# A change to a kernel

A Trainium2 kernel in raw Bass. Each change is traced through the code before it is run; then its result is given, and at the end why.

## The inputs

From the reference program:

~~~python
kernel_name = 'mk_adaln_d2_jaxref_r8_11a483'
~~~

The reference program's inputs, by name, type and shape:

~~~text
L0_attn_inputs: float32 [8, 1024, 128]
L0_attn_Wq: float32 [128, 32]
L0_attn_Wk: float32 [128, 32]
L0_attn_Wvdown: float32 [128, 32]
L0_attn_Wvup: float32 [32, 128]
L0_ffn_Wg: float32 [128, 128]
L0_ffn_bg: float32 [128]
L0_ffn_We: float32 [8, 128, 128]
L0_ffn_be: float32 [8, 128]
L0_c: float32 [8, 128]
L0_wmod: float32 [128, 768]
L1_attn_Wq: float32 [128, 128]
L1_attn_Wk: float32 [128, 128]
L1_attn_Wv: float32 [128, 128]
L1_attn_Wout: float32 [128, 128]
L1_attn_bout: float32 [128]
L1_ffn_W1: float32 [8, 512, 128]
L1_ffn_b1: float32 [8, 512]
L1_ffn_W2: float32 [8, 128, 512]
L1_ffn_b2: float32 [8, 128]
L1_c: float32 [8, 128]
L1_wmod: float32 [128, 768]
~~~

## The kernel

This version passes the check below. Parts that the changes do not touch are left out, as marked.

~~~python
import numpy as np
import concourse.bass as bass
import concourse.mybir as mybir
F32 = mybir.dt.float32
BF16 = mybir.dt.bfloat16
U32 = mybir.dt.uint32
ALU = mybir.AluOpType
ACT = mybir.ActivationFunctionType
AX = mybir.AxisListType
P = 128
B, N, C = 8, 1024, 128
T = N // P
D0 = 32
EXPERTS = 8
HEADS, DH = 16, 8
INTER = 512
KC = INTER // P
BANK = 512
HALVES = N // BANK
QUARTER = BANK // 2
KEPT, LAG, LAG_MOST = 6, 2, 5
# ... lines 22 to 36 left out
VW = DH + 1
COLUMN_TILE = 32
LEAD = 16
PAIRS = B * HEADS // 2
PERIOD = T * HEADS // 2
UNITS = 2 * T
# ... lines 43 to 66 left out
def half_line(half):
    first = 4 * half
# ... lines 69 to 72 left out
    for t in range(first, first + 4):
        out += [(3, ("moe_a", t))] if t > first else []
        out += [(1, ("moe", t))] + ([(1, ("hm", t + 2))] if t < first + 2 else [])
    out += [(1, ("residual", half)), (2, ("stats", 2, half, 0)), (1, ("stats", 2, half, 1)), (1, ("apply", 2, half)), (3, ("channels", 2, half))]
    for w in range(2):
        out += [(2 - w, ("qk1", w, half)), (0, ("parts", w, half))]
    return out + [(1, ("v1", half))]
WEIGHTS_LINE = [(0, ("load_w12",)), (5, ("wout",)), (0, ("w2T",)), (2, ("wff_a",)), (1, ("wff",)), (1, ("x_bias",))]
BACK_LINE = [(0, ("sums_load",)), (6, ("sums",)), (2, ("sums_out",)), (3, ("sums_in",)), (5, ("numerators", 0)), (1, ("numerators", 1)),
# ... lines 82 to 91 stand in the diff
FRONT_FROM, WEIGHTS_FROM, BACK_FROM, LOAD_BEFORE = -200, 90, 132, 11
SWITCH, LIGHT = 0.9, 5.1
def quarters(*stage):
    return [(*stage, half, part) for half in range(2) for part in range(2)]
def lay_out():
    at, filled, busy = {}, set(), {"dve": set(), "act": set()}
# ... lines 98 to 100 left out
        for gap, stage in line:
# ... lines 102 to 116 left out
    for pair in range(HEADS // 2):
# ... lines 118 to 121 left out
    for half in range(HALVES):
# ... lines 123 to 125 left out
ALONE = """
# ... lines 127 to 143 left out
def make_plan():
    first = [(name, *map(int, at)) for name, *at in (words.split() for words in ALONE.split(","))]
    plan, ahead = {}, []
    for (name, n, *more), at in lay_out().items():
        pairs = name in [stage[0] for gap, stage in NM_LINE]
        for b in range(B):
            h, stage = at + 2 * b * PERIOD, (name, b * HEADS // 2 + n if pairs else b, *more)
            if stage in first:
                continue
            if h < -2 * LEAD:
                ahead.append((h, stage))
# ... lines 155 to 161 stand in the diff
        return (len(terms(at[1])) + 3) // 4, True
    if name == "v0":
        return 2, True
    if name == "scores":
        return chunks(at[1])[at[2]][1] / P, True
    if name in ("channels", "channels_b", "transpose_p", "w2T"):
# ... lines 168 to 171 left out
def value_table(plan):
    total = PAIRS * UNITS
    best = {0: (0.0, ())}
    states = []
    for h in range(total + LAG):
        some = [side_work(s) for s in plan.get(h, ())]
        inside, outside = sum(w for w, tiled in some if tiled), sum(w for w, tiled in some if not tiled)
        new = {}
        for left, (cost, at) in best.items():
# ... lines 181 to 187 stand in the diff
                load = inside + outside + 2 * count + SWITCH * ((count > 0 or inside > 0) + (outside > 0))
                sums = cost + max(load, LIGHT) ** 2
                if now not in new or sums < new[now][0]:
                    new[now] = (sums, left, count)
        states.append(new)
        best = {now: (entry[0], ()) for now, entry in new.items()}
    table, now = {}, 0
    for h in range(total + LAG - 1, -1, -1):
        _, left, count = states[h][now]
        table[h], now = count, left
    done = 0
# ... lines 199 to 204 left out
        self.bank, self.filled, self.by, self.emptied, self.before = bank, filled, by, emptied, before
def side_table(first, plan, last):
    table, held, counts, filled = {}, {}, {"act": 0, "dve": 0}, 0
    steps = [s for at in sorted(plan) for s in plan[at]]
    for stages, banks in ((first, 2 * BUFFERS + 1), (steps, 1), (last, 2 * BUFFERS + 1)):
# ... lines 210 to 229 left out
class Engine:
    def __init__(self, e, own):
        self.e, self.own, self.count, self.waited = e, own, 0, {}
    def wait_ge(self, sem, value):
        if value > self.waited.get(sem.name, 0):
            self.waited[sem.name] = value
            self.e.wait_ge(sem, value)
    def tally(self, instruction):
        instruction.then_inc(self.own, 1)
        self.count += 1
        return self.count
SEMAPHORES = """pe_own act_own dve_own pool_own
in_c in_qk in_first in_rest in_x0 in_x1 in_x2 in_x3 be3_in
c_exp c_silu c_transposed cT mod_mm0 mod_mm1 mod gate_mm gate w0_transposed wqkT a0_mm a0 w_transposed wT1 b1T
half_ready two_ones zero_rows low_zero v1_ones pv_zero be_split operands_set ident_bf
side_filled side_act side_dve
up_weights sums0_0 sums0_1 over_sums0_0 over_sums0_1 stats0 stats1 small0 small1 xn0 xn1 stats_attn0 stats_attn1 small_attn0 small_attn1 xn_attn0 xn_attn1 split0_0 split0_1 split1_0 split1_1 later masked nm0 p0 top0 top1 ngmx0 ngmx1 index0 index1 onehot0 onehot1
# ... lines 247 to 253 stand in the diff
    first, plan, last = make_plan()
    values_at = value_table(plan)
    copied_at = {h: units[-1] // UNITS for h, units in values_at.items() if units and units[-1] % UNITS == UNITS - 1}
    side, before_steps = side_table(first, plan, last)
    unit_order, unit_at = unit_table()
    def sb(name, shape, dt=F32):
        return ctx.enter_context(nc.sbuf_tensor(name, shape, dt))
    pv_psum = ctx.enter_context(nc.psum_tensor("pv_psum", [P, BANK], F32))
# ... lines 262 to 265 left out
    ident, tril, iota8 = const_sb[:, 0:P], const_sb[:, P:2 * P], const_sb[:, 2 * P:]
# ... lines 267 to 279 left out
    xs = [sb(f"x{i}", [P, T, C]) for i in range(4)]
# ... lines 281 to 302 left out
    hm = [sb(f"hm{i}", [C, EXPERTS, P]) for i in range(2)]
# ... lines 304 to 306 left out
    v1 = [sb(f"v1_{i}", [P, T, HEADS, VW]) for i in range(2)]
# ... lines 308 to 311 left out
    p0T_first = [p0T[0][:, :, :], p0T[1][:, :, :], spare[:, 2 * (T + 1) * P:3 * (T + 1) * P].rearrange("p (k q) -> p k q", q=P)]
    mx = [sb(f"row_max{i}", [P, 2, T, HALVES]) for i in range(2)]
    nm, nm_r = sb("nm", [P, 2, T]), sb("nm_r", [P, 2, T])
    nm_parts = sb("nm_parts", [P, 2, PARTS, T], BF16)
# ... lines 316 to 321 stand in the diff
    hT_b = sb("hT_b", [C, N])
    st_b, mv_b, sm_b = sb("st_b", [P, T, 6]), sb("mv_b", [P, T, 2]), sb("sm_b", [P, 3, T])
    w1_sb, w2_sb = sb("w1_sb", [P, KC, C]), sb("w2_sb", [C, INTER])
    w2T = sb("w2T", [P, KC, C])
    wmod = [t[:, 0:6 * C].rearrange("p (j c) -> p j c", c=C) for t in (numer, over_sums)]
# ... lines 327 to 332 left out
    wff = sb("wff", [C, 2, C])
    woutb, boutb = sb("woutb", [C, C]), sb("boutb", [P, C])
    products_dram = nc.dram_tensor("products", [2, 2, PRODUCTS, HEADS * DH, N], BF16, kind="Internal").ap()
    masks_dram = nc.dram_tensor("masks_rows", [EXPERTS, N], BF16, kind="Internal").ap()
    attention_dram = nc.dram_tensor("attention", [2, HEADS, VW, N], F32, kind="Internal").ap()
    over_sums_dram = nc.dram_tensor("over_sums_rows", [HEADS, N], F32, kind="Internal").ap()
    def batch_row(b):
        return ident[:, b:b + 1].broadcast_to([P, P])
    def rows(tile):
# ... lines 342 to 344 left out
    def halves(half):
        return slice(4 * half, 4 * half + 4), slice(half * BANK, (half + 1) * BANK)
    def loaded(b):
        return S[f"in_x{b % 4}"], 16 * (b // 4 + 1)
    def operands(g):
# ... lines 350 to 355 stand in the diff
        at = unit_at[kind, n]
        before = unit_order[at - BUFFERS] if at >= BUFFERS else None
        return buffers[at % BUFFERS], before
    def s0_of(b, i):
# ... lines 360 to 368 left out
    def store_parts(queue, b, w, half, some=slice(None)):
        cols = halves(half)[1]
        for r0, r1, part in PART_RUNS[w][some]:
            src = qk1_parts[w][:, part:part + r1 - r0, cols] if w else qk1_parts[w][:, part:part + 1, cols].broadcast_to([P, r1 - r0, BANK])
            dst = products_dram[b % 2, w, r0:r1, :, cols].rearrange("r p n -> p r n")
            queue.dma_start(dst, src).then_inc(S[f"parts{w}"], 16)
    def fetch_operands(queue, g, w):
        b, slot, p0 = g // GROUPS, g % SLOTS, (g % GROUPS) * GROUP
        for of in range(GROUP):
            for hh in range(2):
                head = DH * (2 * (p0 + of) + hh)
                queue.dma_start((q_ops, k_ops)[w][rows_of(hh, K_MAX), slot, of, :],
                                products_dram[b % 2, w, :, head:head + DH, :]).then_inc(S[f"operands{slot}"], 16)
    def rows_of(hh, count):
        return slice(ROW_HALF * hh, ROW_HALF * hh + count)
    def tensor_program():
        e, pe = nc.tensor, Engine(nc.tensor, S["pe_own"])
        def empty(key):
            u = side[key]
            if u.before:
                pe.wait_ge(S["side_" + u.before.by], u.before.emptied)
            return psum[u.bank]
        def emptied(*key):
            u = side[key]
            pe.wait_ge(S["side_" + u.by], u.emptied)
        def tiled(out, weight, moving, start, stop):
            for q in range(0, weight.shape[-1], COLUMN_TILE):
                m = e.matmul(out[q:q + COLUMN_TILE, :], weight[:, q:q + COLUMN_TILE], moving, start=start, stop=stop)
            return m
        def four(v, weight, moving):
            for j in range(4):
                m = tiled(v[:, j * C:(j + 1) * C], weight(j), moving, True, True)
            m.then_inc(S["side_filled"], 1)
# ... lines 402 to 439 left out
            tiled(v, batch_row(b), gate_sb[:, :, :].rearrange("p j c -> p (j c)"), True, True).then_inc(S["side_filled"], 1)
# ... lines 441 to 452 left out
            tiled(v, a0[:, :], hT0[:, halves(half)[1]], True, True).then_inc(S["side_filled"], 1)
# ... lines 454 to 465 left out
            tiled(v[:, 0:w], g0[:, i * P:(i + 1) * P], hT0[:, at:at + w], True, True).then_inc(S["side_filled"], 1)
# ... lines 467 to 499 left out
        def moe_a(b, t):
# ... lines 501 to 504 left out
            pe.wait_ge(S["hm"], b * T + t + 1)
            for k in range(EXPERTS // 2):
                tiled(o, hm[t % 2][:, k, :], we[:, k, :], False, False)
        def moe(b, t):
# ... lines 509 to 512 left out
        def qk1(b, w, half):
            v = empty(("qk1", b, w, half))
            emptied("channels", b, 2, half)
            tiled(v, wT1[:, w, :], hT_f[:, halves(half)[1]], True, True).then_inc(S["side_filled"], 1)
        def v1_stage(b, half):
# ... lines 518 to 520 left out
        def nm_stage(pair):
            v = empty(("nm", pair)).bitcast(BF16)[0:PARTS * 2 * T, 0:P]
            pe.wait_ge(S["nm_split"], pair + 1)
            pe.wait_ge(S["ident_bf"], 1)
            parts = nm_parts[:, :, :, :].rearrange("p h r i -> p (h r i)")
# ... lines 526 to 529 left out
        def w2T_stage(b):
            v = empty(("w2T", b))
            pe.wait_ge(S["w12_in"], 32 * (b + 1))
# ... lines 533 to 535 left out
        def wff_a(b):
# ... lines 537 to 540 left out
        def wff_stage(b):
            v = psum[side["wff", b].bank][:, 0:2 * C]
            for j in range(KC):
                tiled(v[:, C:2 * C], b1T[:, b * KC + j:b * KC + j + 1].broadcast_to([P, P]), w2T[:, j, :], j == 0, False)
            tiled(v[:, C:2 * C], batch_row(b), b2_sb[:, :], False, True).then_inc(S["side_filled"], 1)
        def wout_mm(b, half):
# ... lines 547 to 553 stand in the diff
            transposes(v, xn_b, half)
        def ffn(b, half):
            v = empty(("ffn", b, half))
            emptied("channels_b", b, half)
            emptied("wff", b)
# ... lines 559 to 565 stand in the diff
                pe.wait_ge(S[before[0] + "_done"], before[1] + 1)
            return buffer
        def max_scores(n):
            pair, i, half = n // (2 * T), n // 2 % T, n % 2
            slot, of = pair // GROUP % SLOTS, pair % GROUP
# ... lines 571 to 585 left out
        def values(n):
            pair, kb, half = n // (2 * T), n // 2 % T, n % 2
            b, hp = divmod(pair, HEADS // 2)
            if n % (2 * T) == 0:
                pe.wait_ge(S["pv_zero"], 1)
                pe.wait_ge(S["pv_copied"], pair)
# ... lines 592 to 621 left out
    def scalar_program():
        e, act = nc.scalar, Engine(nc.scalar, S["act_own"])
        def filled(*key):
            act.wait_ge(S["side_filled"], side[key].filled)
            return psum[side[key].bank]
        def four(v):
            return v.rearrange("p (t c) -> p t c", c=C)
# ... lines 629 to 676 left out
        def times_v(b, i):
            v, rows = filled("times_v", b, i), COLUMN_TILE * min(4, len(terms(i)))
# ... lines 679 to 688 left out
        def exp0(b, i):
# ... lines 690 to 694 left out
            if i % 4 == 3:
                tiles = halves(i // 4)[0]
                act.wait_ge(S["low_zero"], 2)
                e.activation(e0[:, tiles], nm0[:, tiles], ACT.Exp, bias=neg[:, :]).then_inc(S[f"sums0_{i // 4}"], 1)
        def transpose_p(b, i, c):
# ... lines 700 to 703 left out
            e.copy(pT[:, some[0]:some[-1] + 1, :].rearrange("p k q -> p (k q)"), v[:, 0:len(some) * P]).then_inc(S["side_act"], 1)
# ... lines 705 to 711 left out
        def onehotT_stage(b, half):
            v, cols = filled("onehotT", b, half), halves(half)[1]
            if b:
                act.wait_ge(S["side_filled"], side["moe", b - 1, 4 * half + 3].filled)
                act.wait_ge(S[f"masks_out{half}"], 16 * b)
            act.wait_ge(S["zero_rows"], 2)
            e.copy(onehotT[0:PARTS * EXPERTS, cols], v.bitcast(BF16)[0:PARTS * EXPERTS, 0:BANK]).then_inc(S["side_act"], 1)
        def moe(b, t):
# ... lines 720 to 723 left out
        def qk1(b, w, half):
            v, cols = filled("qk1", b, w, half), halves(half)[1]
            act.wait_ge(S[f"parts{w}"], 16 * STORES * b)
# ... lines 727 to 731 left out
            e.copy(qk1_rest(w)[:, cols], v).then_inc(S["side_act"], 1)
        def parts(b, w, half):
# ... lines 734 to 736 left out
        def v1_stage(b, half):
            v = filled("v1", b, half)
            act.wait_ge(S["pv_done"], (b - 1) * 2 * PERIOD)
            e.copy(v1[b % 2][:, halves(half)[0], :, 0:DH], v.rearrange("p (t h d) -> p t h d", t=4, d=DH)).then_inc(S["side_act"], 1)
        def nm_stage(pair):
# ... lines 742 to 744 left out
            e.copy(nm_rows[pair % 2][:, :], v).then_inc(S["side_act"], 1)
        def w2T_stage(b):
            v = filled("w2T", b)
            if b:
                act.wait_ge(S["side_filled"], side["wff", b - 1].filled)
            e.copy(w2T[:, :, :].rearrange("p k c -> p (k c)"), v).then_inc(S["side_act"], 1)
        def channels_b(b, half):
            v = filled("channels_b", b, half)
            if b:
                act.wait_ge(S["side_filled"], side["ffn", b - 1, 1].filled)
            e.activation(hT_b[:, halves(half)[1]], v, ACT.Identity, scale=modT[:, 1, 3, b:b + 1], bias=modT[:, 1, 2, b:b + 1]).then_inc(S["side_act"], 1)
        stages = {"gates": gates_stage, "channels": channels, "g0": g0_stage, "v0": v0_stage, "times_v": times_v, "scores": scores, "exp0": exp0,
                  "transpose_p": transpose_p, "gating": gating, "onehotT": onehotT_stage, "moe": moe, "qk1": qk1, "parts": parts, "v1": v1_stage,
                  "nm": nm_stage, "w2T": w2T_stage, "channels_b": channels_b}
        def exps(n):
            if n >= KEPT:
                act.wait_ge(S["pv_done"], n - KEPT + 1)
            act.wait_ge(S["exp_filled"], n + 1)
            act.wait_ge(S["side_filled"], side["times_v", 0, T - 1].filled)
            e.activation(p_sb[n % KEPT][:, :, :], unit("exp", n)[0][:, :, :], ACT.Exp).then_inc(S["exp_done"], 1)
        def copy_values(pair):
# ... lines 766 to 772 stand in the diff
            if name in stages:
                stages[name](*at)
        for h in range(-2 * LEAD, PAIRS * UNITS + 2):
            if 0 <= h < PAIRS * UNITS:
# ... lines 777 to 785 left out
    def vector_program():
        e, dve = nc.vector, Engine(nc.vector, S["dve_own"])
        def after(instruction):
            dve.wait_ge(dve.own, dve.tally(instruction))
        def filled(*key):
            dve.wait_ge(S["side_filled"], side[key].filled)
            return psum[side[key].bank]
        def four(v):
            return v.rearrange("p (t c) -> p t c", c=C)
# ... lines 795 to 797 left out
        e.memset(low[3 * COLUMN_TILE:P, 1, :], 0.0).then_inc(S["low_zero"], 1)
# ... lines 799 to 810 left out
        def norm_apply(src, xn, sm, half, small, signal):
            dve.wait_ge(*small)
            tiles = halves(half)[0]
# ... lines 814 to 816 left out
        def stats(b, which, half, part):
            if which == 0:
                dve.wait_ge(*loaded(b))
            if which == 1:
                dve.wait_ge(S["side_dve"], side["up", b, half].emptied)
# ... lines 822 to 832 left out
        for half, part in ((0, 0), (0, 1), (1, 0), (1, 1)):
# ... lines 834 to 869 left out
        def parts(b, w, half):
# ... lines 871 to 885 left out
        def up(b, half):
            o, x, tiles = four(filled("up", b, half)), xs[b % 4], halves(half)[0]
# ... lines 888 to 893 left out
        def wg_stage(b, half):
            v = filled("wg", b, half)
            dve.wait_ge(S["side_filled"], side["channels", b, 1, half].filled)
            e.tensor_tensor(xn_f[:, halves(half)[0], :], four(v), bg_rows[:, :].unsqueeze(1).broadcast_to([P, 4, C]), op=ALU.add).then_inc(S["side_dve"], 1)
        def top(b, half, part):
            dve.wait_ge(S["side_dve"], side["wg", b, half].emptied)
            for t in two(half, part):
                m = e.max(top8[:, t, :], xn_f[:, t, :])
            m.then_inc(S[f"top{half}"], 1)
        def index(b, half, part):
            dve.wait_ge(S[f"top{half}"], 2 * b + part + 1)
# ... lines 905 to 907 left out
        def onehot_stage(b, half):
            tiles = halves(half)[0]
# ... lines 910 to 914 left out
            e.tensor_tensor(onehot[:, tiles, :, :], iota8.unsqueeze(1).unsqueeze(1).broadcast_to([P, 4, PARTS, EXPERTS]),
                            eidx_f[:, tiles].unsqueeze(2).unsqueeze(3).broadcast_to([P, 4, PARTS, EXPERTS]), op=ALU.is_equal).then_inc(S[f"onehot{half}"], 1)
        def over_gating(b, half):
            tiles = halves(half)[0]
            dve.wait_ge(S[f"gexp{half}"], b + 1)
            e.reciprocal(gp[:, tiles], gsum[:, tiles]).then_inc(S[f"gp{half}"], 1)
# ... lines 921 to 930 left out
        def hm_stage(b, t):
# ... lines 932 to 935 left out
            if t >= 2:
                dve.wait_ge(S["side_filled"], side["moe", b, t - 2].filled)
            cols = slice(t * P, (t + 1) * P)
            e.tensor_tensor(hm[t % 2][:, :, :], masks[:, :, cols], hT_f[:, cols].unsqueeze(1).broadcast_to([C, EXPERTS, P]),
                            op=ALU.mult).then_inc(S["hm"], 1)
        def residual(b, q):
            if b:
                return
            tiles, x = halves(q)[0], xs[b % 4]
            dve.wait_ge(S["side_act"], side["moe", b, 4 * q + 3].emptied)
            after(e.tensor_tensor(xn_f[:, tiles, :], xn_f[:, tiles, :], gates[b % 3][:, 1, :].unsqueeze(1).broadcast_to([P, 4, C]), op=ALU.mult))
            e.tensor_tensor(x[:, tiles, :], x[:, tiles, :], xn_f[:, tiles, :], op=ALU.add).then_inc(S[f"x2_{q}"], 1)
        def maxima(pair):
            dve.wait_ge(S["max_done"], 2 * T * (pair + 1))
            dve.wait_ge(S["nm_split"], pair)
            e.tensor_reduce(nm[:, :, :], mx[pair % 2][:, :, :, :], axis=AX.X, op=ALU.max, negate=True).then_inc(S["nm"], 1)
        def wff_stage(b):
            v = filled("wff", b)
            dve.wait_ge(S["side_act"], side["gates", b].emptied)
            if b:
                dve.wait_ge(S["side_filled"], side["ffn", b - 1, 1].filled)
                dve.wait_ge(S["x_wff"], b)
            e.tensor_tensor(wff[:, :, :], v[:, 0:2 * C].rearrange("p (j c) -> p j c", c=C),
# ... lines 959 to 978 stand in the diff
                return
            dve.wait_ge(S["side_filled"], side["channels_b", b - 1, half].filled)
# ... lines 981 to 991 stand in the diff
            dve.wait_ge(S["nm"], pair - 1)
            e.tensor_reduce(mx[pair % 2][:, :, i, half], unit("max", n)[0][:, :, :], axis=AX.X, op=ALU.max).then_inc(S["max_done"], 1)
        for name, *at in first:
            if (name, *at) == GATE_AT:
# ... lines 996 to 1009 left out
    def gpsimd_program():
        e, pool = nc.gpsimd, Engine(nc.gpsimd, S["pool_own"])
        def after(instruction):
            pool.wait_ge(pool.own, pool.tally(instruction))
        def norm_small(mv, sm, half, signal):
            tiles = halves(half)[0]
            e.tensor_scalar(sm[:, 0, tiles], mv[:, tiles, 0], -1.0, 0.0, ALU.mult, ALU.add)
            after(e.tensor_scalar(sm[:, 1, tiles], mv[:, tiles, 1], 1.0, EPS, ALU.mult, ALU.add))
            e.tensor_tensor(sm[:, 2, tiles], sm[:, 1, tiles], minus_half[:, tiles], op=ALU.pow).then_inc(signal, 1)
        def norm_apply(src, xn, sm, half, small, signal):
            pool.wait_ge(*small)
            tiles = halves(half)[0]
# ... lines 1022 to 1045 left out
        def gates_stage(b):
# ... lines 1047 to 1050 left out
            e.tensor_tensor(wvub[:, :], wvu[:, :], gates[b % 3][:, 0, :], op=ALU.mult).then_inc(S["up_weights"], 1)
        def sums0(b, half):
            tiles = halves(half)[0]
# ... lines 1054 to 1059 left out
        def parts(b, w, half):
# ... lines 1061 to 1078 left out
        def scores(b, i, c):
# ... lines 1080 to 1084 left out
            if c == len(chunks(i)) - 1:
# ... lines 1086 to 1092 left out
                e.tensor_scalar(rest[:, 0:n], s[:, P:P + n], 0.0, NEG, ALU.is_equal, ALU.mult).then_inc(S["masked"], 1)
        def top(b, half, part):
            if not part:
                return
            tiles = halves(half)[0]
            pool.wait_ge(S[f"top{half}"], 2 * b + 2)
            e.tensor_scalar(ngmx[:, tiles], top8[:, tiles, 0], -1.0, 0.0, ALU.mult, ALU.add).then_inc(S[f"ngmx{half}"], 1)
        def hm_stage(b, t):
# ... lines 1101 to 1105 left out
            pool.wait_ge(S["side_filled"], side["moe", *before].filled)
            cols = slice(t * P, (t + 1) * P)
            e.tensor_tensor(hm[t % 2][:, :, :], masks[:, :, cols], hT_f[:, cols].unsqueeze(1).broadcast_to([C, EXPERTS, P]),
                            op=ALU.mult).then_inc(S["hm"], 1)
        def residual(b, q):
            if b == 0:
                return
            tiles, x = halves(q)[0], xs[b % 4]
            pool.wait_ge(S["side_act"], side["moe", b, 4 * q + 3].emptied)
            after(e.tensor_tensor(xn_f[:, tiles, :], xn_f[:, tiles, :], gates[b % 3][:, 1, :].unsqueeze(1).broadcast_to([P, 4, C]), op=ALU.mult))
            e.tensor_tensor(x[:, tiles, :], x[:, tiles, :], xn_f[:, tiles, :], op=ALU.add).then_inc(S[f"x2_{q}"], 1)
        def nm_split(pair):
            pool.wait_ge(S["nm"], pair + 1)
            if pair:
                pool.wait_ge(S["side_filled"], side["nm", pair - 1].filled)
# ... lines 1121 to 1123 left out
            e.tensor_tensor(nm_parts[:, :, 2, :], nm_r[:, :, :], nm_parts[:, :, 1, :], op=ALU.subtract).then_inc(S["nm_split"], 1)
        def wout_stage(b):
# ... lines 1126 to 1128 left out
            if b:
                pool.wait_ge(S["side_filled"], side["wout_mm", b - 1, 1].filled)
            e.tensor_tensor(woutb[:, :], wT1[:, 3, :], gate[:, 2, :], op=ALU.mult)
            e.tensor_tensor(boutb[:, :], bout_rows[:, :], gate[:, 2, :], op=ALU.mult).then_inc(S["wout"], 1)
        def x_bias(b):
            x = xs[b % 4]
            pool.wait_ge(S["wout"], b + 1)
            for half in range(HALVES):
                pool.wait_ge(*norm("xn", b, 2, half))
            e.tensor_tensor(x[:, :, :], x[:, :, :], rows(boutb[:, :]), op=ALU.add).then_inc(S["x_bias"], 1)
        def numerators(b, half):
            if b == B - 1:
                return
            pool.wait_ge(S["numer_in"], 16 * (b + 1))
# ... lines 1143 to 1148 stand in the diff
            pool.wait_ge(S["stats_b"], 2 * b + half + 1)
            norm_small(mv_b, sm_b, half, S["small_b"])
        def apply_b(b, half):
            if b == B - 1:
                return
            pool.wait_ge(S["a0"], 1)
            if b:
                pool.wait_ge(S["side_filled"], side["channels_b", b - 1, half].filled)
            norm_apply(xs[b % 4], xn_b, sm_b, half, (S["small_b"], 2 * b + half + 1), S["xn_b"])
        def x_wff(b):
            x = xs[b % 4]
            pool.wait_ge(S["side_dve"], side["wff", b].emptied)
# ... lines 1161 to 1167 stand in the diff
        for name, *at in first:
            if name in stages and (name, *at) not in quarters("stats", 0, 0):
                stages[name](*at)
        for h in range(-2 * LEAD, PAIRS * UNITS + 2):
            for name, *at in plan.get(h, ()):
                if name in stages:
# ... lines 1174 to 1177 left out
    def sync_program():
        e, sp = nc.sync, Engine(nc.sync, None)
        def load_x(b):
            if b >= 4:
                sp.wait_ge(S[f"out{b % 2}"], 32 * ((b - 4) // 2 + 1))
            e.dma_start(xs[b % 4][:, :, :], x_in[b].rearrange("(t p) c -> p t c", p=P)).then_inc(S[f"in_x{b % 4}"], 16)
# ... lines 1184 to 1191 left out
        sp.wait_ge(S["zero_rows"], 3)
# ... lines 1193 to 1200 left out
        sp.wait_ge(S["be_split"], 1)
        for j in range(PARTS):
            e.dma_start(be3[j * EXPERTS:(j + 1) * EXPERTS, :], be_parts[:, j, :]).then_inc(S["be3_in"], 16)
        def parts(b, w, half):
            sp.wait_ge(S[f"split{w}_{half}"], b + 1)
            if b >= 2:
                for g in range((b - 1) * GROUPS - GROUPS, (b - 1) * GROUPS):
                    sp.wait_ge(*operands(g))
            store_parts(e, b, w, half, slice(1, None) if (b, w) == (0, 1) else slice(None))
        def masks_out(b, half):
            cols = halves(half)[1]
            sp.wait_ge(S["side_act"], side["onehotT", b, half].emptied)
            sp.wait_ge(S[f"masks_in{half}"], 16 * b)
            e.dma_start(masks_dram[:, cols], onehotT[0:EXPERTS, cols]).then_inc(S[f"masks_out{half}"], 16)
        def masks_load(b, half):
            cols = halves(half)[1]
            sp.wait_ge(S[f"masks_out{half}"], 16 * (b + 1))
            if b:
                sp.wait_ge(S["hm"], (b - 1) * T + 4 * half + 4)
            e.dma_start(masks[:, :, cols], masks_dram[:, cols].unsqueeze(0).broadcast_to([C, EXPERTS, BANK])).then_inc(S[f"masks_in{half}"], 16)
        def load_operands(g):
            sp.wait_ge(S["operands_set"], 2)
            if g >= SLOTS:
                sp.wait_ge(S["exp_filled"], 2 * T * GROUP * (g - SLOTS + 1))
            for w in range(2):
                sp.wait_ge(S[f"parts{w}"], 16 * STORES * (g // GROUPS + 1))
                fetch_operands(e, g, w)
        def nm_stage(pair):
            buf, slot, of = pair % 2, pair // GROUP % SLOTS, pair % GROUP
            sp.wait_ge(S["side_act"], side["nm", pair].emptied)
            for hh in range(2):
# ... lines 1232 to 1238 stand in the diff
                sp.wait_ge(S["numer_in"], 16 * (b - 1))
                sp.wait_ge(S["sums_in"], 16 * (b - 1))
            for hh in range(2):
                for part in range(2):
                    q = 32 * (2 * hh + part)
                    dst = attention_dram[b % 2, 2 * hp + hh, :, :].rearrange("r (h p c) -> p r h c", h=HALVES, p=2)
                    e.dma_start(dst[part], o_sb[q:q + VW, :].rearrange("r (h c) -> r h c", h=HALVES)).then_inc(S["attention_out"], 16)
        def load_w12(b):
            if b:
                sp.wait_ge(S["side_filled"], side["wff", b - 1].filled)
            sp.wait_ge(S["wT1"], 1)
            sp.wait_ge(S["gate"], 1)
# ... lines 1251 to 1279 stand in the diff
                stages[name](*at)
        load_operands(0)
        load_x(2)
        load_x(3)
        for h in range(-2 * LEAD, PAIRS * UNITS + 2):
            g, within = divmod(h + 2 * LEAD + LOAD_BEFORE, UNITS * GROUP)
# ... lines 1286 to 1295 left out
        for half in range(2):
            sp.wait_ge(S[f"out{half}"], 32 * (B // 2))
            sp.wait_ge(S[f"parts{half}"], 16 * STORES * B)
# ... lines 1299 to 1321 left out
~~~

## The check

Each version is built for the chip and then run in the instruction-level simulator with its race detector on. The run must end, and the outputs must be finite and agree with the reference within bounds. A version can fail by a data race, a semaphore race, a deadlock, NaN or inf, wrong values, a read of memory that it has not written, or a refusal by the build. The simulator fills memory that was never written with NaN and refuses most reads of bytes that still belong to an earlier tile. The race detector takes semaphore waits and drains, with what follows from them, as order. Queue order serves between TensorE's matmuls and transposes, except in the row-tile case below; on another engine it does not order a compute instruction's write after an earlier compute instruction's read, whatever the distance. It also counts as data races, when nothing orders them, two engines on one PSUM bank and 32-partition quadrant, reads included; two matmuls from different row tiles of one tiling mode into one bank and quadrant; and two Pool instructions in which different Q7 cores both read or both write the same 16 partitions, the cores being counted from each operand's start partition. A wait on an engine's compute instruction covers its earlier compute instructions. Most reads of SBUF or PSUM bytes last written under another tensor's name are refused, padding included.

## Change 1, to the kernel above

~~~diff
--- before.py
+++ after.py
@@ -82,10 +82,18 @@
              (2, ("wout_mm", 0)), (3, ("wout_mm", 1)), (1, ("stats_b", 0, 0)), (1, ("stats_b", 0, 1)), (1, ("stats_b", 1, 0)),
              (2, ("apply_b", 0)), (1, ("stats_b", 1, 1)), (1, ("apply_b", 1)), (1, ("x_wff",)), (3, ("channels_b", 0)), (2, ("ffn", 0)),
              (1, ("channels_b", 1)), (2, ("ffn", 1))]
+STRAIGHT = (HEADS // 2 - 2, HEADS // 2 - 1)
+LAST_BESIDE = [(-26, ("last_weights",)), (-26, ("sums_load",)), (-22, ("sums",)), (-20, ("sums_out",)), (-19, ("sums_in",)),
+               (-14, ("last_sums", 0, 0)), (-13, ("last_sums", 0, 1)), (-12, ("spread", 0, 0)), (-11, ("spread", 0, 1)),
+               (-10, ("last_wout", 0, 0)), (-9, ("last_wout", 0, 1)), (-8, ("numerators", 0)), (-7, ("numerators", 1)),
+               (-6, ("wout_mm", 0)), (-5, ("wout_mm", 1))]
+LAST_LINE = [("last_sums", 1, 0), ("last_sums", 1, 1), ("spread", 1, 0), ("spread", 1, 1), ("last_wout", 1, 0), ("stats_b", 0, 0), ("stats_b", 0, 1),
+             ("last_wout", 1, 1), ("stats_b", 1, 0), ("stats_b", 1, 1), ("apply_b", 0), ("apply_b", 1), ("x_wff_half", 0),
+             ("x_wff_half", 1), ("channels_b", 0), ("ffn", 0), ("channels_b", 1), ("ffn", 1)]
 NM_LINE = [(0, ("maxima",)), (1, ("nm_split",)), (5, ("nm",))]
 EMPTIED_BY = {"gates": "act", "channels": "act", "g0": "act", "v0": "act", "scores": "act", "transpose_p": "act",
               "times_v": "act", "up": "dve", "wg": "dve", "onehotT": "act", "moe": "act", "qk1": "act", "v1": "act",
-              "w2T": "act", "wff": "dve", "wout_mm": "dve", "channels_b": "act", "ffn": "dve", "nm": "act"}
+              "w2T": "act", "wff": "dve", "last_sums": "dve", "spread": "dve", "wout_mm": "dve", "last_wout": "dve", "channels_b": "act", "ffn": "dve", "nm": "act"}
 ZERO_TEST_ON_DVE = 2
 ON_DVE = {"stats", "softmax", "up", "wg", "top", "index", "onehot", "over_gating", "wff", "wout_mm", "stats_b", "ffn", "maxima"}
 ON_ACT = {"exp0", "gating"} | {name for name, by in EMPTIED_BY.items() if by == "act"} - {"nm"}
@@ -155,7 +163,9 @@
             elif b < B - 1 or stage[0] not in [stage[0] for gap, stage in BACK_LINE]:
                 plan.setdefault(h, []).append(stage)
     first += [stage for h, stage in sorted(ahead, key=lambda some: some[0])]
-    return first, plan, [(s[0], B - 1, *s[1:]) for gap, s in BACK_LINE]
+    for at, (name, *more) in LAST_BESIDE:
+        plan.setdefault(PAIRS * UNITS + at, []).append((name, B - 1, *more))
+    return first, plan, [(s[0], B - 1, *s[1:]) for s in LAST_LINE]
 def side_work(stage):
     name, *at = stage
     if name == "times_v":
@@ -181,7 +191,7 @@
             for count in range(3):
                 now = left + (h < total) - count
                 done = min(h + 1, total) - now
-                if not max(0, min(LAG, total + LAG - 1 - h)) <= now + max(0, LAG - 1 - h) or now > LAG_MOST or done - count < 0:
+                if not max(0, min(LAG, total + LAG - 1 - h)) <= now + max(0, LAG - 1 - h) or now > min(LAG_MOST, max(LAG, total + LAG - 1 - h)) or done - count < 0:
                     continue
                 if count == 2 and (done - 1) % UNITS == 0:
                     continue
@@ -247,7 +257,7 @@
 masks_out0 masks_out1 masks_in0 masks_in1 hm gexp0 gexp1 gp0 gp1 x2_0 x2_1 parts0 parts1
 max_filled max_done exp_filled exp_done pv_done pv_copied attention_out operands0 operands1 operands2 operands3
 nm nm_split maxima0 maxima1
-w12_in wout x_bias sums_in numer_in recip over_sums_out over_sums_in numer stats_b small_b xn_b x_wff out0 out1""".split()
+w12_in wout x_bias sums_in numer_in recip over_sums_out over_sums_in numer stats_b small_b xn_b x_wff last_zero last_weights out0 out1""".split()
 def build(nc, ctx, x_in, Wq0, Wk0, Wvdown, Wvup, Wg, bg, We, be, c0, wmod0,
           Wq1, Wk1, Wv1, Wout, bout, W1, b1, W2, b2, c1, wmod1, consts, select, out):
     S = {name: ctx.enter_context(nc.semaphore(name)) for name in SEMAPHORES}
@@ -316,6 +326,9 @@
     nm_rows = [sb(f"nm_rows{i}", [PARTS * 2 * T, P], BF16) for i in range(2)]
     o_sb = sb("o_sb", [P, BANK])
     numer = sb("numer", [HEADS * DH, N])
+    last_weights = [hm[0][:, 2 * i:2 * i + 2, :] for i in range(2)]
+    last_over = hm[0][:, 4, 0:32].rearrange("p (i h k q) -> p i h k q", i=2, h=HALVES, k=2)
+    last_numer = [hm[1][:, 4 * i:4 * i + 4, :].rearrange("p k q -> p (k q)") for i in range(2)]
     sums = sb("sums", [HEADS * T, P])
     over_sums = sb("over_sums", [HEADS * DH, N])
     xn_b = sb("xn_b", [P, T, C])
@@ -350,6 +363,11 @@
         return S[f"operands{g % SLOTS}"], 4 * GROUP * 16 * (g // SLOTS + 1)
     def maxima_in(pair):
         return S[f"maxima{pair % 2}"], 2 * 16 * (pair // 2 + 1)
+    def copies_of(i, half):
+        return PAIRS + half if i else PAIRS - 1
+    def heads_of(b):
+        heads = HEADS if b < B - 1 else HEADS - 2 * len(STRAIGHT)
+        return slice(0, heads), slice(0, DH * heads)
     def norm(name, b, which, half):
         return (S[f"{name}{half}"], 2 * b + which) if which else (S[f"{name}_attn{half}"], b + 1)
     def unit(kind, n):
@@ -547,7 +565,32 @@
             v = empty(("wout_mm", b, half))
             pe.wait_ge(S["numer"], 2 * b + half + 1)
             pe.wait_ge(S["wout"], b + 1)
-            four(v, lambda j: numer[:, (4 * half + j) * P:(4 * half + j + 1) * P], woutb[:, :])
+            rows = heads_of(b)[1]
+            four(v, lambda j: numer[rows, (4 * half + j) * P:(4 * half + j + 1) * P], woutb[rows, :])
+        def last_sums(b, i, half):
+            v = empty(("last_sums", b, i, half))
+            pe.wait_ge(S["pv_copied"], copies_of(i, half))
+            for k in range(2):
+                at = half * QUARTER + k * P
+                m = e.matmul(v[:, 4 * k:4 * k + 4], o_sb[:, at:at + P], ident[:, DH::COLUMN_TILE], start=True, stop=True)
+            m.then_inc(S["side_filled"], 1)
+        def spread(b, i, half):
+            v = empty(("spread", b, i, half))
+            emptied("last_sums", b, i, half)
+            for k in range(2):
+                for j in range(4):
+                    q = COLUMN_TILE * j
+                    m = e.matmul(v[q:q + COLUMN_TILE, k * P:(k + 1) * P], last_over[:, i, half, k, j:j + 1].broadcast_to([P, COLUMN_TILE]), ident, start=True, stop=True)
+            m.then_inc(S["side_filled"], 1)
+        def last_wout(b, i, half):
+            v = empty(("last_wout", b, i, half))
+            emptied("spread", b, i, half)
+            pe.wait_ge(S["last_weights"], 64 * (i + 1))
+            for part in range(2):
+                for k in range(2):
+                    at, j = half * QUARTER + k * P, 2 * part + k
+                    m = tiled(v[:, j * C:(j + 1) * C], last_numer[i][:, at:at + P], last_weights[i][:, part, :], True, True)
+            m.then_inc(S["side_filled"], 1)
         def channels_b(b, half):
             v = empty(("channels_b", b, half))
             pe.wait_ge(S["xn_b"], 2 * b + half + 1)
@@ -559,7 +602,7 @@
             four(v, lambda j: hT_b[:, (4 * half + j) * P:(4 * half + j + 1) * P], wff[:, 0, :])
         stages = {"gates": gates_stage, "channels": channels, "g0": g0_stage, "v0": v0_stage, "scores": scores, "transpose_p": transpose_p,
                   "times_v": times_v, "up": up, "wg": wg_stage, "onehotT": onehotT_stage, "moe_a": moe_a, "moe": moe,
-                  "qk1": qk1, "v1": v1_stage, "nm": nm_stage, "w2T": w2T_stage, "wff_a": wff_a, "wff": wff_stage, "wout_mm": wout_mm, "channels_b": channels_b, "ffn": ffn}
+                  "qk1": qk1, "v1": v1_stage, "nm": nm_stage, "w2T": w2T_stage, "wff_a": wff_a, "wff": wff_stage, "wout_mm": wout_mm, "last_sums": last_sums, "spread": spread, "last_wout": last_wout, "channels_b": channels_b, "ffn": ffn}
         def buffer_of(kind, n):
             buffer, before = unit(kind, n)
             if before:
@@ -766,7 +809,14 @@
             act.wait_ge(S["pv_done"], UNITS * (pair + 1))
             act.wait_ge(S["attention_out"], 64 * pair)
             act.wait_ge(S["be3_in"], PARTS * 16)
-            e.copy(o_sb[:, :], pv_psum[:, :]).then_inc(S["pv_copied"], 1)
+            if pair == PAIRS - 1:
+                act.wait_ge(S["side_dve"], side["spread", B - 1, 0, 1].emptied)
+            if pair < PAIRS - 1:
+                e.copy(o_sb[:, :], pv_psum[:, :]).then_inc(S["pv_copied"], 1)
+                return
+            for half in range(HALVES):
+                cols = slice(half * QUARTER, (half + 1) * QUARTER)
+                e.copy(o_sb[:, cols], pv_psum[:, cols]).then_inc(S["pv_copied"], 1)
         for name, *at in first:
             if (name, *at) in early:
                 early[name, *at]()
@@ -959,20 +1009,39 @@
                             gates[b % 3][:, 3, :].unsqueeze(1).broadcast_to([P, 2, C]), op=ALU.mult).then_inc(S["side_dve"], 1)
         def sums_stage(b):
             dve.wait_ge(S["sums_in"], 16 * (b + 1))
-            e.reciprocal(sums[:, :], sums[:, :]).then_inc(S["recip"], 1)
+            rows = slice(0, T * heads_of(b)[0].stop)
+            e.reciprocal(sums[rows, :], sums[rows, :]).then_inc(S["recip"], 1)
         def numerators(b, half):
             if b < B - 1:
                 return
             dve.wait_ge(S["numer_in"], 16 * (b + 1))
             dve.wait_ge(S["over_sums_in"], 16 * (b + 1))
-            cols = halves(half)[1]
-            e.tensor_tensor(numer[:, cols], numer[:, cols], over_sums[:, cols], op=ALU.mult).then_inc(S["numer"], 1)
+            rows, cols = heads_of(b)[1], halves(half)[1]
+            e.tensor_tensor(numer[rows, cols], numer[rows, cols], over_sums[rows, cols], op=ALU.mult).then_inc(S["numer"], 1)
+        def last_sums(b, i, half):
+            v = filled("last_sums", b, i, half)
+            dve.wait_ge(S["side_filled"], side["moe", b, T - 2].filled)
+            e.reciprocal(last_over[:, i, half, :, :].rearrange("p k q -> p (k q)"), v[:, 0:8]).then_inc(S["side_dve"], 1)
+        def spread(b, i, half):
+            v, cols = filled("spread", b, i, half), slice(half * QUARTER, (half + 1) * QUARTER)
+            dve.wait_ge(S["side_filled"], side["moe", b, T - 1].filled)
+            e.tensor_tensor(last_numer[i][:, cols], o_sb[:, cols], v[:, 0:QUARTER], op=ALU.mult).then_inc(S["side_dve"], 1)
+        def last_wout(b, i, half):
+            v, x, tiles = filled("last_wout", b, i, half), xs[b % 4], halves(half)[0]
+            dve.wait_ge(S["x_bias"], b + 1)
+            dve.wait_ge(S["side_dve"], side["wout_mm", b, half].emptied if i else 0)
+            e.tensor_tensor(x[:, tiles, :], four(v), x[:, tiles, :], op=ALU.add).then_inc(S["side_dve"], 1)
+        def x_wff_half(b, half):
+            x, tiles = xs[b % 4], halves(half)[0]
+            dve.wait_ge(S["side_dve"], side["wff", b].emptied)
+            dve.wait_ge(S["xn_b"], 2 * b + half + 1)
+            after(e.tensor_tensor(x[:, tiles, :], x[:, tiles, :], wff[:, 1, :].unsqueeze(1).broadcast_to([P, 4, C]), op=ALU.add))
         def wout_mm(b, half):
             v, x, tiles = filled("wout_mm", b, half), xs[b % 4], halves(half)[0]
             dve.wait_ge(S["x_bias"], b + 1)
             e.tensor_tensor(x[:, tiles, :], four(v), x[:, tiles, :], op=ALU.add).then_inc(S["side_dve"], 1)
         def stats_b(b, half, part):
-            dve.wait_ge(S["side_dve"], side["wout_mm", b, half].emptied)
+            dve.wait_ge(S["side_dve"], side[("wout_mm", b, half) if b < B - 1 else ("last_wout", b, 1, half)].emptied)
             norm_stats(xs[b % 4], st_b, mv_b, half, part, S["stats_b"])
         def apply_b(b, half):
             if b < B - 1:
@@ -981,11 +1050,12 @@
             norm_apply(xs[b % 4], xn_b, sm_b, half, (S["small_b"], 2 * b + half + 1), S["xn_b"])
         def ffn(b, half):
             v, x, tiles = filled("ffn", b, half), xs[b % 4], halves(half)[0]
-            dve.wait_ge(S["x_wff"], b + 1)
+            if b < B - 1:
+                dve.wait_ge(S["x_wff"], b + 1)
             e.tensor_tensor(x[:, tiles, :], four(v), x[:, tiles, :], op=ALU.add).then_inc(S["side_dve"], 1)
         stages = {"stats": stats, "apply": apply, "parts": parts, "softmax": softmax, "up": up, "wg": wg_stage,
                   "top": top, "index": index, "onehot": onehot_stage, "over_gating": over_gating, "maxima": maxima, "later": later, "hm": hm_stage, "residual": residual, "wff": wff_stage,
-                  "sums": sums_stage, "numerators": numerators, "wout_mm": wout_mm, "stats_b": stats_b, "apply_b": apply_b, "ffn": ffn}
+                  "sums": sums_stage, "numerators": numerators, "wout_mm": wout_mm, "last_sums": last_sums, "spread": spread, "last_wout": last_wout, "stats_b": stats_b, "apply_b": apply_b, "x_wff_half": x_wff_half, "ffn": ffn}
         def row_max(n):
             pair, i, half = n // (2 * T), n // 2 % T, n % 2
             dve.wait_ge(S["max_filled"], n + 1)
@@ -1143,6 +1213,9 @@
             pool.wait_ge(S["over_sums_in"], 16 * (b + 1))
             cols = halves(half)[1]
             e.tensor_tensor(numer[:, cols], numer[:, cols], over_sums[:, cols], op=ALU.mult).then_inc(S["numer"], 1)
+        def last_weights_stage(b):
+            pool.wait_ge(S["side_filled"], side["moe", b, T - 2].filled)
+            e.memset(hm[0][:, 0:4, :], 0.0).then_inc(S["last_zero"], 1)
         def stats_b(b, half, part):
             if not part:
                 return
@@ -1161,7 +1234,7 @@
             pool.wait_ge(S["xn_b"], 2 * b + 2)
             e.tensor_tensor(x[:, :, :], x[:, :, :], rows(wff[:, 1, :]), op=ALU.add).then_inc(S["x_wff"], 1)
         stages = {"gates": gates_stage, "sums0": sums0, "stats": stats, "apply": apply, "parts": parts, "later": later, "scores": scores,
-                  "top": top, "hm": hm_stage, "residual": residual, "nm_split": nm_split, "wout": wout_stage, "x_bias": x_bias, "numerators": numerators,
+                  "top": top, "hm": hm_stage, "residual": residual, "nm_split": nm_split, "last_weights": last_weights_stage, "wout": wout_stage, "x_bias": x_bias, "numerators": numerators,
                   "stats_b": stats_b, "apply_b": apply_b, "x_wff": x_wff}
         for v in (be3[:, :], onehotT[:, :], b2_sb[:, :], gate_sb[:, :, :]):
             e.memset(v, 0.0).then_inc(S["zero_rows"], 1)
@@ -1232,7 +1305,17 @@
                 at = ROW_HALF * hh + K_MAX
                 dst = q_ops[at:at + PARTS, slot, of, :].rearrange("r (i q) -> r i q", q=P)
                 e.dma_start(dst, nm_rows[buf][PARTS * T * hh:PARTS * T * (hh + 1), :]).then_inc(S[f"maxima{buf}"], 16)
+        def last_weights_load(b):
+            sp.wait_ge(S["wout"], b + 1)
+            sp.wait_ge(S["last_zero"], 1)
+            for i, hp in enumerate(STRAIGHT):
+                for hh in range(2):
+                    for part in range(2):
+                        q, head = COLUMN_TILE * (2 * hh + part), DH * (2 * hp + hh)
+                        e.dma_start(last_weights[i][q:q + DH, part, :], woutb[head:head + DH, :]).then_inc(S["last_weights"], 16)
         def values_out(pair):
+            if pair - PAIRS + HEADS // 2 in STRAIGHT:
+                return
             b, hp = divmod(pair, HEADS // 2)
             sp.wait_ge(S["pv_copied"], pair + 1)
             if b >= 2:
@@ -1251,29 +1334,32 @@
             e.dma_start(w1_sb[:, :, :], W1[b].rearrange("(k o) c -> o k c", o=P)).then_inc(S["w12_in"], 16)
             e.dma_start(w2_sb[:, :], W2[b]).then_inc(S["w12_in"], 16)
         def sums_load(b):
-            sp.wait_ge(S["attention_out"], 64 * (b + 1) * HEADS // 2)
+            sp.wait_ge(S["attention_out"], 64 * (b * HEADS + heads_of(b)[0].stop) // 2)
             if b:
                 sp.wait_ge(S["side_filled"], side["wout_mm", b - 1, 1].filled)
                 sp.wait_ge(S["over_sums_out"], 16 * b)
             sp.wait_ge(S["gate"], 1)
             sp.wait_ge(S["mod"], 2)
-            e.dma_start(sums[:, :], attention_dram[b % 2, :, DH, :].rearrange("h (i q) -> h i q", q=P)).then_inc(S["sums_in"], 16)
-            e.dma_start(numer[:, :], attention_dram[b % 2, :, 0:DH, :]).then_inc(S["numer_in"], 16)
+            heads, rows = heads_of(b)
+            e.dma_start(sums[0:T * heads.stop, :], attention_dram[b % 2, heads, DH, :].rearrange("h (i q) -> h i q", q=P)).then_inc(S["sums_in"], 16)
+            e.dma_start(numer[rows, :], attention_dram[b % 2, heads, 0:DH, :]).then_inc(S["numer_in"], 16)
         def sums_out(b):
             sp.wait_ge(S["recip"], b + 1)
             sp.wait_ge(S["over_sums_in"], 16 * b)
-            e.dma_start(over_sums_dram.rearrange("h (i q) -> (h i) q", q=P), sums[:, :]).then_inc(S["over_sums_out"], 16)
+            heads = heads_of(b)[0]
+            e.dma_start(over_sums_dram[heads, :].rearrange("h (i q) -> (h i) q", q=P), sums[0:T * heads.stop, :]).then_inc(S["over_sums_out"], 16)
         def sums_in(b):
             sp.wait_ge(S["over_sums_out"], 16 * (b + 1))
             sp.wait_ge(S["numer"], 2 * b)
-            e.dma_start(over_sums[:, :], over_sums_dram.unsqueeze(1).broadcast_to([HEADS, DH, N])).then_inc(S["over_sums_in"], 16)
+            heads, rows = heads_of(b)
+            e.dma_start(over_sums[rows, :], over_sums_dram[heads, :].unsqueeze(1).broadcast_to([heads.stop, DH, N])).then_inc(S["over_sums_in"], 16)
         def ffn(b, half):
             tiles = halves(half)[0]
             sp.wait_ge(S["side_dve"], side["ffn", b, half].emptied)
             e.dma_start(out[b].rearrange("(t p) c -> p t c", p=P)[:, tiles, :], xs[b % 4][:, tiles, :]).then_inc(S[f"out{b % 2}"], 16)
             if half and b + 4 < B:
                 load_x(b + 4)
-        stages = {"parts": parts, "masks_out": masks_out, "masks_load": masks_load, "nm": nm_stage, "load_w12": load_w12, "sums_load": sums_load,
+        stages = {"parts": parts, "masks_out": masks_out, "masks_load": masks_load, "nm": nm_stage, "load_w12": load_w12, "last_weights": last_weights_load, "sums_load": sums_load,
                   "sums_out": sums_out, "sums_in": sums_in, "ffn": ffn}
         for name, *at in first:
             if name in stages:
~~~

### Trace

1. The hunks in order.
- Plan: `STRAIGHT` = (6, 7), `LAST_BESIDE` (steps near the end), `LAST_LINE` (new tail), and three new DVE-emptied PSUM stages `last_sums`, `spread`, `last_wout`.
- `make_plan` puts `LAST_BESIDE` into `plan` for b = 7 and returns `LAST_LINE` as `last`.
- `value_table`: a tighter cap on the lag near the end.
- Semaphores `last_zero`, `last_weights`.
- Views: `last_weights` and `last_over` in `hm[0]`, `last_numer` in `hm[1]`.
- Helpers `copies_of`, `heads_of`.
- TensorE: `wout_mm` on fewer rows, and the three new stages.
- ScalarE: `copy_values` split in two for the last pair, with a new wait.
- VectorE: row-limited reciprocal and numerators, the new stages, `x_wff_half`.
- Pool: `last_weights_stage` memset.
- Sync: `last_weights_load`, an early return in `values_out`, row-limited `sums_load`, `sums_out`, `sums_in`.

2. Layout of `o_sb`. Stores read rows `q:q + VW` with q = 32*(2*hh+part), so values are at rows q..q+7 and the sum at q+8. `ident[:, DH::COLUMN_TILE]` picks columns 8, 40, 72, 104. The matmul gives v[n, 4k+j] = o_sb[32j+8, at+n], a [128, 8] result in one bank. Source column half*256 + k*128 of part is token tile 4*half + 2*part + k, and `last_wout` uses `j = 2 * part + k`. This agrees.

3. `spread` broadcasts column j to 32 weights against `ident`, so rows 32j..32j+31 hold the inverse sum per token. Its k = 1 matmul clears only has_written bits; nothing accumulates, so the k = 0 data survive, as the Trainium skill's PSUM page states. VectorE then takes one PSUM input and one SBUF input. Legal.

4. Does `hm` reuse destroy live data? The memset covers `hm[0][:, 0:4, :]` and waits for `moe` t = 6, the last use of `hm[0]`. `last_over` sits in index 4, outside the memset, and waits for the same matmul. `last_numer` is in `hm[1]` and waits for `moe` t = 7. Rows outside the eight loaded per tile are zero in `last_weights`, so the sum row adds nothing. Closed.

5. `last_weights_load`: 2 x 2 x 2 = 8 DMAs of +16, 64 per i. `last_wout` waits `64 * (i + 1)`. For i = 0 the value 64 can be reached while DMAs of i = 1 are also in flight on the same semaphore. The Trainium skill's DMA page says that such a wait can pass before the earlier transfers have fully landed, and that queue order is not completion order. The printed lines put no wait between the two sets. This is a real weakness. Sixteen steps lie between the load (-26) and the first use (-10), so its effect depends on timing or on how the detector treats it. Kept as possible.

6. x order for b = 7. `last_wout(0, half)` adds into x after `x_bias`. `wout_mm` follows; in `plan` the side stages use one bank, so `u.before.emptied` chains every fill behind the preceding drain. The i = 1 stages wait for `wout_mm` explicitly. `stats_b` waits for `last_wout` i = 1. Closed.

7. Stores for attention. Each `values_out` issues 2 x 2 DMAs, each `.then_inc(S["attention_out"], 16)`, which is 64 per pair. PAIRS = 8*16//2 = 64. The new return is taken when `pair - PAIRS + HEADS // 2 in STRAIGHT`: pair 62 gives 6, pair 63 gives 7. Pairs 0..61 store, so the semaphore ends at 62*64 = 3968.

8. Who waits on it? `sums_load`, b = 7: 64*(7*16 + 12)//2 = 64*62 = 3968, met. For b = 0: 64*16//2 = 512, eight pairs, met. The other printed waiter is the ScalarE `copy_values`: `act.wait_ge(S["attention_out"], 64 * pair)`, left unchanged as context.
- pair 0: 0, skipped.
- pair 1: 64, given by pair 0's store.
- pair 32: 2048, given by pairs 0..31.
- pair 62: 3968, given by pairs 0..61.
- pair 63: 4032, which needs a store of pair 62.

9. Can anything else supply the missing 64? Pair 62 returns before any DMA, and the printed `attention_out` increments are only those in `values_out`. Does a line in `copy_values` skip the wait for pair 63? The hunk starts at line 766, right after `def copy_values(pair):`. The wait precedes `if pair == PAIRS - 1:`, and the special branch then only adds the `spread` wait. `Engine.wait_ge` drops a wait only if a value as large was already waited for; 4032 exceeds 3968. The wait is issued and cannot be met.

10. Is pair 63's copy really needed? `last_sums(1, half)` waits `pv_copied` for 64 + half, that is 64 and 65. The increments are 63 from pairs 0..62 plus two from pair 63. Without pair 63's copy TensorE stops at `last_sums(7, 1, 0)`, VectorE at its fill, and sync at `ffn` for b = 7. ScalarE never reaches the tail's `channels_b`.

11. The other new ScalarE wait, on `spread(7, 0, 1)`, needs pair 62's copy (63 increments), TensorE at step -11 and VectorE. The planned lag decides whether pair 62's last value matmul precedes `last_sums` at step -14 on TensorE; the calling lines are left out, so this stays open and is not needed.

12. Remaining row limits: `heads_of(7)` gives 12 heads, 96 rows, and `sums` rows 0..95. Load, reciprocal, store, broadcast, multiply and the K = 96 matmul all use the same bounds. Every byte read is written. Closed.

13. Weighing: the shared semaphore of step 5 is a possible race, met earlier in time but dependent on completion order. The wait of step 8 is certain on every schedule: 4032 asked of a semaphore that stops at 3968. The forecast is that ScalarE hangs at the last pair's copy and the run ends in a deadlock.

Verdict before the run: it deadlocks (chance of passing: 4 in 100).

### Result

The version failed with a semaphore race.

~~~text
SemaphoreRace: PE (I-17188) waits for semaphore $216 last_weights >= 64, which can be met by SP (I-29785) (incremented it to 16), SP (I-29786) (incremented it to 32), SP (I-29787) (incremented it to 48), SP (I-29788) (incremented it to 64) and also by SP (I-29789) (incremented it to 80), SP (I-29790) (incremented it to 96), SP (I-29791) (incremented it to 112), SP (I-29792) (incremented it to 128): on hardware the wait may pass after either.
~~~

## Trying a fix

Step 5: PE's wait `last_weights >= 64` can be met by SP's 16 to 64 or its 80 to 128; only 128 proves every load landed. Step 8 separately leaves pair 63 asking 4032 of `attention_out`, which stops at 3968; its target needs a cap.

~~~diff
--- before.py
+++ after.py
@@ -586,5 +586,5 @@
             v = empty(("last_wout", b, i, half))
             emptied("spread", b, i, half)
-            pe.wait_ge(S["last_weights"], 64 * (i + 1))
+            pe.wait_ge(S["last_weights"], 64 * len(STRAIGHT))
             for part in range(2):
                 for k in range(2):
@@ -808,5 +808,5 @@
         def copy_values(pair):
             act.wait_ge(S["pv_done"], UNITS * (pair + 1))
-            act.wait_ge(S["attention_out"], 64 * pair)
+            act.wait_ge(S["attention_out"], 64 * min(pair, PAIRS - len(STRAIGHT)))
             act.wait_ge(S["be3_in"], PARTS * 16)
             if pair == PAIRS - 1:
~~~

At 128 all eight loads are counted and no increment remains. Pair 63 now asks 3968, already met; pair 62 has no store to wait for, and the `spread` wait guards its reads of `o_sb`. All loads come before the first use, so the larger count adds no cycle. The left-out calling lines and the tail, perhaps not reached yet, remain the risk. Chance of passing: 85 in 100.

The patched version passed the check.

The run confirms that the check finds no race in the patched version and that it ends; it was not run on a chip. Waiting for all eight loads cures the fault. It gives up starting on `last_weights[0]` while `last_weights[1]` still loads, which one semaphore per set would keep. The cap on `attention_out` rests on the count in the printed lines: no run tested that hunk alone.

## Why change 1 failed

Where the increments that a wait counts come from DMAs in flight, as here, one that it does not count is safe only when ordered after the wait or after the increments it counts. The loads of `last_weights[1]` are ordered after neither, and the Trainium skill's DMA page describes this hazard for transfers in flight that share a semaphore. Before the change these loads did not exist. On a chip the early pass could let `last_wout` multiply by zeros or part of the rows; with the planned gap, rarely (not run).

The trace in hindsight. Step 13 went wrong. Step 5 had found the deciding fault and the right page, but filed it as possible, so that "its effect depends on timing or on how the detector treats it". The check reports a wait that some increments can meet "and also" others, which depends on the program's order and not on completion times.

Step 13 also let the certain hang outrank a fault it called "met earlier in time". `("last_wout", 0, 0)` stands at -10 in `LAST_BESIDE`, while the copy of pair 63 needs that pair's last values, which come later.

The count of steps 7 to 9 holds: 62 × 64 = 3968 against 4032 for pair 63. No run shows that hang, since the race stopped the version first; the patched version removes it with `64 * min(pair, PAIRS - len(STRAIGHT))`, which gives 3968.

To carry over. When a change issues several DMAs on one semaphore with no wait between them, check each wait below the full sum: it is a race, however long the planned gap, unless the increments it does not count are ordered after it or after those it counts. Rank it by where it is met, ahead of a certain hang that comes later.
